# A change to a kernel

A Trainium2 kernel in raw Bass. Each change is traced through the code before it is run; then its result is given, and at the end why.

## The inputs

From the reference program:

~~~python
kernel_name = 'mk_xattn_ffn_d1_seqx_r4_9cdcb7'
~~~

The reference program's inputs, by name, type and shape:

~~~text
x: float32 [16, 128, 1024]
ctx_4096: float32 [16, 128, 1024]
L0_ffn_gate_codes: int32 [2752, 1024]
L0_ffn_gate_scales: float32 [2752, 16]
L0_ffn_up_codes: int32 [2752, 1024]
L0_ffn_up_scales: float32 [2752, 16]
L0_ffn_down_codes: int32 [1024, 2752]
L0_ffn_down_scales: float32 [1024, 43]
~~~

## The kernel

This version passes the check below. Parts that the changes do not touch are left out, as marked.

~~~python
from contextlib import ExitStack
import concourse.bass as bass
from concourse import mybir
F32 = mybir.dt.float32
F32R = mybir.dt.float32r
I32 = mybir.dt.int32
BF16 = mybir.dt.bfloat16
ALU = mybir.AluOpType
ACT = mybir.ActivationFunctionType
AX = mybir.AxisListType
P = 128
HEADS = 8
BLOCK = 64
EPS = 1e-5
WIDE = 512
XS = 4
LR = 4
LINES = [(0.30380716919898987, 1.1266502141952515), (0.1301555633544922, 0.12570476531982422),
         (0.09966795146465302, 0.014562471769750118), (0.09105003625154495, 0.0),
         (0.08134990185499191, -0.0017696022987365723), (0.09180294722318649, -0.02929653413593769),
         (0.12190717458724976, -0.16882604360580444), (0.2770431637763977, -1.2163453102111816)]
CENTRE = 7.0
class Batch:
    def __init__(self, p, j):
        self.n = p * XS + j
        self.xslot, self.xround = j % XS, p + j // XS
        self.slot, self.round = j % 2, p * (XS // 2) + j // 2
class Steps:
    def __init__(self, sem):
        self.sem, self.base, self.local = sem, 0, 0
    def mark(self, ins):
        ins.then_inc(self.sem, 1)
        self.local += 1
        return self.base + self.local
    def enter(self, p, per, first=0):
        start = self.base + self.local - first * per
        self.base, self.local, self.start, self.per = p * per + start, 0, start, per
    def leave(self, end):
        assert self.local == self.per, (self.local, self.per)
        self.base, self.local = self.start + end * self.per, 0
def wait(eng, sem, value):
    if not (isinstance(value, int) and value <= 0):
        eng.wait_ge(sem, value)
def xattn_ffn(nc, x, ctx, gu_codes, gu_scales, d_codes, d_scales, out):
    B, C, N = x.shape
    T = B * C
    GU = gu_codes.shape[0]
    KT = d_codes.shape[0]
    HT = N // P
    TB = T // WIDE
    TT = T // P
    HALF = P // 2
    QT = WIDE // P
    FULL = KT - 1
    ITEM = HT * P
    assert C == P and ITEM == N and GU == 2 * FULL + 1 and N == 2 * WIDE and T == TB * WIDE
    assert QT == XS and B % XS == 0 and B >= 2 * XS and FULL % 2 == 1 and TB == 4
    NI = GU + KT
    x1_dram = nc.dram_tensor("x1_scratch", (B, P, N), F32).ap()
    wd_dram = nc.dram_tensor("wd_scratch", (KT, P, N), F32).ap()
    inter_dram = nc.dram_tensor("inter_scratch", (TT, P, KT, P), F32).ap()
    with ExitStack() as st:
        def sb(name, shape, dt):
            return st.enter_context(nc.sbuf_tensor(name, shape, dt))
        def sem(name):
            return st.enter_context(nc.semaphore(name))
        R1 = sb("R1", [P, 2 * HT * T], F32R)
        R2 = sb("R2", [P, 8 * ITEM], F32R)
        F = sb("F", [P, 15 * N], F32)
        ident = sb("ident", [P, P], F32)
        headmask = sb("headmask", [P, P], F32)
        headsel = sb("headsel", [P, HEADS], F32)
        halfneg = sb("halfneg", [P, 1], F32)
        one = sb("one", [P, 1], F32)
        bn = sb("bn", [P, 2, 6], F32)
        bn2 = sb("bn2", [P, 2, 6], F32)
        mv = sb("mv", [P, 2], F32)
        mv2 = sb("mv2", [P, 2], F32)
        veps = sb("veps", [P, 1], F32)
        veps2 = sb("veps2", [P, 1], F32)
        rstd = sb("rstd", [P, 1], F32)
        rstd2 = sb("rstd2", [P, 1], F32)
        nmr = sb("nmr", [P, 1], F32)
        nmr2 = sb("nmr2", [P, 1], F32)
        nkmax = sb("nkmax", [P, 1], F32)
# ... lines 86 to 89 left out
        banks = [st.enter_context(nc.psum_tensor(f"bank{i}", [P, 2, WIDE], F32)) for i in range(4)]
        xh, xl = [R1[:, :].rearrange("p (b q t n) -> p b q t n", b=TB, q=2, t=HT)[:, :, q] for q in range(2)]
        wgu = R2[:, :].rearrange("p (s q g n) -> p s q g n", s=2, q=2, g=2)
        def f(i, n=1):
            return F[:, i * N:(i + n) * N]
# ... lines 95 to 104 left out
        expq = [f(4), f(11)]
        expk, expkT, ctxT, rdenw, x2 = f(5), f(6), f(7), f(8), f(10)
        pCtxT, pAttn, pX2T = [banks[i][:, :, :].rearrange("p a n -> p (a n)") for i in (0, 2, 3)]
        pRdenT, pExpkT = pAttn, pCtxT
        pDen = banks[1][:, 0, 0:HT * HEADS]
        pKV = banks[1][:, 1, 0:P]
        HW = KT * WIDE
        IT = KT * P
        wdh, wdl = [R1[:, 0:2 * HW].rearrange("p (k q n) -> p k q n", k=KT, q=2)[:, :, q] for q in range(2)]
        WB = 2 * HT * WIDE // (2 * WIDE)
        ih = [R2[:, 0:IT], R1[:, 2 * HW:2 * HW + IT]]
        il = [R1[:, 2 * HW + IT:2 * HW + 2 * IT], R1[:, 2 * HW + 2 * IT:2 * HW + 3 * IT]]
        FS = 15
# ... lines 118 to 126 left out
        GROUPS = [(0, 4), (4, 8), (8, 12), (12, FS), (FS, FS + 2), (FS + 2, FS + 4), (FS + 4, FS + 6), (FS + 6, KT)]
# ... lines 128 to 130 left out
        x1_free = [sem(f"x1_free{s}") for s in range(2)]
# ... lines 132 to 135 left out
        expk_turned, expkT_ready = sem("expk_turned"), sem("expkT_ready")
        den_done, rden_ready, rdenw_ready = sem("den_done"), sem("rden_ready"), sem("rdenw_ready")
        rksum_ready, rden_turned = sem("rksum_ready"), sem("rden_turned")
        kv_done, kvs_ready, softq_ready = sem("kv_done"), sem("kvs_ready"), sem("softq_ready")
        attn_done, x1_ready, x2_ready = sem("attn_done"), sem("x1_ready"), sem("x2_ready")
        x2_turned, xh_ready, xl_ready = sem("x2_turned"), sem("xh_ready"), sem("xl_ready")
        codes_in = [sem(f"codes_in{s}") for s in range(2)]
        scales_in = [sem(f"scales_in{s}") for s in range(2)]
        code7_ready, line_ready, lines_merged = sem("code7_ready"), sem("line_ready"), sem("lines_merged")
        w_ready, wh_ready, wl_ready = sem("w_ready"), sem("wh_ready"), sem("wl_ready")
        wd_stored = [sem(f"wd_stored{s}") for s in range(2)]
        gate_done, up_done, silu_ready = sem("gate_done"), sem("up_done"), sem("silu_ready")
        blocks_done = sem("blocks_done")
# ... lines 149 to 161 left out
        NCONST = 3
        LOOPS = B // XS - 1
        PAIRS = FULL // 2
        TILES = 2 * TT
        def batch(p, k, d):
            if isinstance(p, int) and not 0 <= p * XS + k - d < B:
                return None
            return Batch(p, k - d)
        def mixer(engine, turn, stages, before=None, after=None, first=0):
            for k in range(first, XS):
                turn(0, k)
            with engine.Fori(0, LOOPS) as p:
                if before:
                    before(p)
                for k in range(XS, 2 * XS):
                    turn(p, k)
            if after:
                after()
            for k in range(XS, XS + stages - 1):
                turn(LOOPS, k)
        def tokens_of(v, b):
            cols = slice(b.xslot * P, (b.xslot + 1) * P)
            if isinstance(b.n, int):
                return v[:, b.xround, :, cols]
            return v[:, bass.ds(b.xround, 1), :, cols].rearrange("p o t n -> p (o t) n")
        block = st.enter_context(nc.Block())
        @block.sync
        def _(sp):
            def load_codes(n, slot, src):
                sp.dma_start(codes[slot], src).then_inc(codes_in[slot], 16)
            def load_scales(n, slot, src):
                sp.dma_start(scales[slot], src.unsqueeze(1).to_broadcast([2, BLOCK, ITEM])).then_inc(scales_in[slot], 16)
            def at(a, i):
                return a[i] if isinstance(i, int) else a[bass.ds(i, 1)].rearrange("o p n -> (o p) n")
            def load_item(n, slot, cod, scl, i):
                wait(sp, code7_ready, n - 1)
                load_codes(n, slot, at(cod, i))
                wait(sp, w_ready, n - 1)
                load_scales(n, slot, at(scl, i))
            def load_x(b):
                sp.dma_start(xs[b.xslot], at(x, b.n)).then_inc(x_in[b.xslot], 16)
            def load_ctx(b):
                sp.dma_start(cs[b.slot], at(ctx, b.n)).then_inc(ctx_in[b.slot], 16)
            load_item(0, 0, gu_codes, gu_scales, 0)
            load_item(1, 1, gu_codes, gu_scales, 1)
            def mixer_turn(p, k):
                b, old = batch(p, k, 0), batch(p, k, XS)
                if old:
                    sp.wait_ge(x1_ready, old.n + 1)
                if b and batch(p, k, 2):
                    load_x(b)
                    sp.wait_ge(ctx_turned, b.n - 1)
                    sp.wait_ge(expk_ready, b.n - 1)
                    load_ctx(b)
                if old:
                    sp.dma_start(at(x1_dram, old.n), x1[old.slot]).then_inc(x1_free[old.slot], 16)
            load_x(Batch(0, 0))
            load_ctx(Batch(0, 0))
            sp.wait_ge(code7_ready, 2)
            load_ctx(Batch(0, 1))
            sp.wait_ge(w_ready, 2)
            load_x(Batch(0, 1))
            sp.wait_ge(wl_ready, 2)
            mixer(sp, mixer_turn, XS)
            load_codes(2, 0, d_codes[0])
            sp.wait_ge(ctx_turned, B)
            sp.wait_ge(expk_ready, B)
            load_codes(3, 1, gu_codes[2])
            sp.wait_ge(x1_free[0], 16 + B // 2 * 16)
            sp.wait_ge(x2_ready, B - 1)
            load_scales(2, 0, d_scales[0])
            mixer_turn(LOOPS, 2 * XS - 1)
            sp.wait_ge(x1_free[1], 16 + B // 2 * 16)
            sp.wait_ge(x2_ready, B)
            load_scales(3, 1, gu_scales[2])
            def store_block(c, tb, rows=None):
                s = tb % 2
                sp.wait_ge(blocks_done, c * TB + tb + 1 + TB)
                if rows is None:
                    dst = inter_dram[tb * QT:(tb + 1) * QT, :, bass.ds(c, 1), :].rearrange("q p o n -> p (q o) n")
                    sp.dma_start(dst, inter[s].rearrange("p (q n) -> p q n", q=QT)).then_inc(inter_stored[s], 16)
                    return
                for a in range(2):
                    dst = inter_dram[tb * QT:(tb + 1) * QT, a * HALF:(a + 1) * HALF, c, :].rearrange("q p n -> p q n")
                    sp.dma_start(dst, inter[s][0:HALF, :].rearrange("p (q n) -> p q n", q=QT)).then_inc(inter_stored[s], 16)
            def store_wd(c, par):
                sp.wait_ge(w_ready, c * 3 + 3)
                sp.dma_start(at(wd_dram, c), w[par]).then_inc(wd_stored[par], 16)
            with sp.Fori(0, PAIRS) as p:
# ... lines 251 to 261 left out
            def load_stage(half, g):
                a, b = GROUPS[g]
                src = wd_dram[a:b, :, half * WIDE:(half + 1) * WIDE].rearrange("k p n -> p k n")
                if a < FS:
                    dst = F[:, a * WIDE:b * WIDE].rearrange("p (k n) -> p k n", n=WIDE)
                else:
                    r = rest[a - FS]
                    dst = R2[:, r:r + (b - a) * WIDE].bitcast(F32).rearrange("p (k n) -> p k n", n=WIDE)
                sp.dma_start(dst, src).then_inc(stage_in[g], 16)
            def load_tile(t, slot, half, cols=(0, KT)):
                g = t + half * TT
                wait(sp, il_ready, g - 1)
                a, b = cols
                dst = it[slot][:, a * P:b * P].rearrange("p (k n) -> p k n", n=P)
                src = inter_dram[t] if isinstance(t, int) else \
                    inter_dram[bass.ds(t, 1)].rearrange("o p k n -> (o p) k n")
                sp.dma_start(dst, src[:, a:b, :]).then_inc(inter_in[slot], 16)
            c = FULL - 1
            load_item(NI - 1, 0, d_codes, d_scales, KT - 1)
            store_wd(c, c % 2)
            store_block(c, 0)
            store_block(c, 1)
            sp.wait_ge(code7_ready, NI)
            sp.wait_ge(wd_stored[0], 16 * (FULL // 2 + 1))
            sp.wait_ge(wd_stored[1], 16 * (FULL // 2))
# ... lines 287 to 300 left out
            store_block(FULL, 1, HALF)
            sp.wait_ge(up_done, FULL * TB)
            load_stage(0, 4)
            load_stage(0, 5)
            store_block(FULL, 2, HALF)
            load_stage(0, 6)
            store_block(FULL, 3, HALF)
            sp.wait_ge(gate_done, TB * KT)
            load_stage(0, 7)
            for s in range(2):
# ... lines 311 to 314 left out
            def load_x1(t, slot, half):
                sp.dma_start(xo[slot], at(x1_dram, t)[:, half * WIDE:(half + 1) * WIDE]).then_inc(x1_in[slot], 16)
            def store_y(t, slot, half):
                sp.wait_ge(y_ready, t + half * TT + 1)
                sp.dma_start(at(out, t)[:, half * WIDE:(half + 1) * WIDE], yo[slot]).then_inc(y_stored[slot], 16)
            def tile_pair(q, half):
                for s in range(2):
                    t = q * 2 + s
                    load_tile(t, s, half)
                    store_y(t - 2, s, half)
                    load_x1(t, s, half)
# ... lines 326 to 342 left out
        def _(pool):
            own = Steps(pool_step)
            m = [own.mark(nc.gpsimd.memset(a, v)) for a, v in
                 ((ident[:, :], 0.0), (headmask[:, :], 1.0), (headsel[:, :], 1.0), (halfneg[:, :], -0.5), (one[:, :], 1.0))]
            pool.wait_ge(pool_step, m[-1])
            nc.gpsimd.affine_select(out=ident[:, :], in_=ident[:, :], compare_op=ALU.not_equal, fill=1.0, base=0,
                                    pattern=[[-1, P]], channel_multiplier=1).then_inc(consts_ready, 1)
            D = P // HEADS
            for a, cols in ((headmask[:, :].rearrange("p (h d) -> p h d", h=HEADS), D), (headsel[:, :].unsqueeze(2), 1)):
                k = own.mark(nc.gpsimd.affine_select(out=a, in_=a, compare_op=ALU.is_ge, fill=0.0, base=0,
                                                     pattern=[[-D, HEADS], [0, cols]], channel_multiplier=1))
                pool.wait_ge(pool_step, k)
                nc.gpsimd.affine_select(out=a, in_=a, compare_op=ALU.is_ge, fill=0.0, base=D - 1,
                                        pattern=[[D, HEADS], [0, cols]], channel_multiplier=-1).then_inc(consts_ready, 1)
            def power(src_ready, n, dst, src, ready):
                pool.wait_ge(src_ready, n + 1)
                nc.gpsimd.tensor_tensor(dst, src, halfneg[:, :], ALU.pow).then_inc(ready, 1)
            def mixer_turn(p, k):
                a, b, c = batch(p, k, 0), batch(p, k, 3), batch(p, k, 1)
                if a:
                    wait(pool, expq_ready, a.n)
                    power(veps_ready, a.n, rstd[:, :], veps[:, :], rstd_ready)
                if b:
                    wait(pool, x2_ready, b.n)
                    power(veps2_ready, b.n, rstd2[:, :], veps2[:, :], rstd2_ready)
                if c:
                    pool.wait_ge(rden_ready, c.n + 1)
                    wait(pool, rden_turned, c.n)
                    nc.gpsimd.tensor_tensor(rdenw.rearrange("p (t d) -> p t d", d=D),
                                            rden[:, :].unsqueeze(2).to_broadcast([P, HT * HEADS, D]),
                                            one[:, :].unsqueeze(2).to_broadcast([P, HT * HEADS, D]),
                                            ALU.mult).then_inc(rdenw_ready, 1)
            mixer(pool, mixer_turn, 4)
        def lines_of(act, n, s, middle=None):
            act.wait_ge(code7_ready, n + 1)
            for q in range(8):
                if q < LR:
                    wait(act, lines_merged, (n - 1) * 6 + [4, 4, 5, 6][q])
                else:
                    act.wait_ge(lines_merged, n * 6 + [1, 1, 2, 3][q - LR])
                slope, offset = LINES[q]
                nc.scalar.activation(lines[q % LR], code7[s], ACT.Copy, bias=offset, scale=slope).then_inc(line_ready, 1)
                if q == LR - 1 and middle:
                    middle()
        @block.scalar
        def _(act):
            def hi_of(n, s, c, g, par):
                act.wait_ge(w_ready, n + 1)
                wait(act, up_done, (c - 1) * TB)
                nc.scalar.activation(wgu[:, par, 0, g], w[s], ACT.Copy).then_inc(wh_ready, 1)
            def mixer_turn(p, k):
                a, b, c = batch(p, k, 0), batch(p, k, 3), batch(p, k, 2)
                if a:
                    act.wait_ge(nmr_ready, a.n + 1)
                    wait(act, attn_done, a.n - 1)
                    nc.scalar.activation(expq[a.slot], xs[a.xslot], ACT.Exp, bias=nmr[:, :], scale=rstd[:, :]).then_inc(expq_ready, 1)
                    act.wait_ge(kmax_ready, a.n + 1)
                    wait(act, expk_turned, a.n)
                    wait(act, rksum_ready, a.n)
                    nc.scalar.activation(expk, cs[a.slot], ACT.Exp, bias=nkmax[:, :], accum_out=ksum[:, :]).then_inc(expk_ready, 1)
                if b:
                    act.wait_ge(x2_turned, b.n + 1)
                    nc.scalar.copy(tokens_of(xh, b), pX2T.rearrange("p (t n) -> p t n", t=HT)).then_inc(xh_ready, 1)
                if a:
                    act.wait_ge(ctx_turned, a.n + 1)
                    wait(act, kv_done, a.n)
                    nc.scalar.copy(ctxT, pCtxT).then_inc(ctxT_ready, 1)
                    act.wait_ge(expk_turned, a.n + 1)
                    nc.scalar.copy(expkT, pExpkT).then_inc(expkT_ready, 1)
                if c:
                    act.wait_ge(nmr2_ready, c.n + 1)
                    nc.scalar.activation(x2, x1[c.slot], ACT.Identity, bias=nmr2[:, :], scale=rstd2[:, :]).then_inc(x2_ready, 1)
            lines_of(act, 0, 0)
            lines_of(act, 1, 1, lambda: hi_of(0, 0, 0, 0, 0))
            hi_of(1, 1, 0, 1, 0)
            mixer(act, mixer_turn, 2)
            def silu_of(c, tb):
                act.wait_ge(gate_done, c * TB + tb + 1)
                act.wait_ge(blocks_done, c * TB + tb - 1 + TB)
                nc.scalar.activation(silu[tb % 2], banks[tb][:, 0, :], ACT.Silu).then_inc(silu_ready, 1)
            def chunk_pair(p, first=0):
                for j in range(2):
                    c = p * 2 + j
# ... lines 426 to 435 left out
            def last_turns():
                mixer_turn(LOOPS, XS + 1)
                mixer_turn(LOOPS, XS + 2)
# ... lines 439 to 453 left out
            def last_block(tb):
                s = tb % 2
                act.wait_ge(gate_done, FULL * TB + tb + 1)
                act.wait_ge(blocks_done, FULL * TB + tb - 1 + TB)
                nc.scalar.activation(silu[s][0:HALF, :], banks[tb][0:HALF, 0, :], ACT.Silu).then_inc(silu_ready, 1)
                act.wait_ge(inter_stored[s], 16 * (2 * FULL + 2 * (tb // 2)))
                nc.scalar.copy(inter[s][0:HALF, :], banks[tb][HALF:P, 0, :]).then_inc(up_copied, 1)
            def split_weights(half, a=0, b=KT):
                for k in range(a, b):
                    for g, first_last in enumerate(GROUPS):
                        if first_last[0] == k:
                            act.wait_ge(stage_in[g], 16 * (half + 1))
                    if half:
                        act.wait_ge(down_step, KT * (TT - 1) + k + 1)
                    nc.scalar.copy(wdh[:, k, :], stage[k]).then_inc(wdh_ready, 1)
            def split_tile(g, slot, uses):
                act.wait_ge(inter_in[slot], uses)
                wait(act, down_step, (g - 1) * KT)
                nc.scalar.copy(ih[slot], it[slot]).then_inc(ih_ready, 1)
            last_block(0)
# ... lines 474 to 477 left out
            act.wait_ge(inter_in[0], 16)
            act.wait_ge(up_done, FULL * TB)
            nc.scalar.copy(ih[0][:, 0:FS * P], it[0][:, 0:FS * P]).then_inc(ih_first, 1)
            last_block(3)
# ... lines 482 to 497 left out
        @block.vector
        def _(dve):
            own = Steps(dve_step)
            def after(token):
                dve.wait_ge(dve_step, token)
            for i in range(TB):
                nc.vector.memset(bn[:, 0, i:i + 1], 0.0).then_inc(blocks_done, 1)
            for s in range(2):
                nc.vector.memset(bn[:, 1, s:s + 1], 0.0).then_inc(x1_free[s], 16)
            def centre(n, s):
                dve.wait_ge(codes_in[s], centre_round(n))
                nc.vector.tensor_scalar(code7[s], codes[s], CENTRE, None, ALU.subtract).then_inc(code7_ready, 1)
            def centre_round(n):
                return 16 * (n // 2 + 1)
            def merge(n, s, round_, middle=None, w_free=None):
                at = lambda q: lines[q % LR]
                vt = nc.vector
                dve.wait_ge(line_ready, n * 8 + 2)
                vt.scalar_tensor_tensor(low, at(0), 0.0, at(1), ALU.min, ALU.min).then_inc(lines_merged, 1)
                for q in (2, 3):
                    dve.wait_ge(line_ready, n * 8 + q + 1)
                    dve.wait_ge(lines_merged, n * 6 + q - 1)
                    vt.tensor_tensor(low, low, at(q), ALU.min).then_inc(lines_merged, 1)
                if middle:
                    middle()
                dve.wait_ge(line_ready, n * 8 + 6)
                vt.tensor_tensor(high, at(4), at(5), ALU.max).then_inc(lines_merged, 1)
                for q in (6, 7):
                    dve.wait_ge(line_ready, n * 8 + q + 1)
                    dve.wait_ge(lines_merged, n * 6 + q - 2)
                    vt.tensor_tensor(high, high, at(q), ALU.max).then_inc(lines_merged, 1)
                if w_free:
                    dve.wait_ge(*w_free)
                dve.wait_ge(lines_merged, n * 6 + 6)
                after(own.mark(vt.scalar_tensor_tensor(w[s], high, 0.0, low, ALU.max, ALU.add)))
                dve.wait_ge(scales_in[s], round_)
                vt.tensor_tensor(w[s], w[s], scales[s], ALU.mult).then_inc(w_ready, 1)
            def lo_of(m, s, g, par):
                dve.wait_ge(wh_ready, m + 1)
                nc.vector.tensor_tensor(wgu[:, par, 1, g], w[s], wgu[:, par, 0, g].bitcast(F32), ALU.subtract).then_inc(wl_ready, 1)
            centre(0, 0)
            merge(0, 0, 16, lambda: centre(1, 1))
            def first_lo():
                dve.wait_ge(w_ready, 1)
                lo_of(0, 0, 0, 0)
            merge(1, 1, 16, first_lo)
            def stats(src, bn_, mv_, veps_, ready):
                for i in range(2):
                    nc.vector.bn_stats(bn_[:, i, :], src[:, i * WIDE:(i + 1) * WIDE])
                dve.drain()
                after(own.mark(nc.vector.bn_aggr(mv_[:, :], bn_[:, :, :].rearrange("p a n -> p (a n)"))))
                nc.vector.tensor_scalar(veps_[:, :], mv_[:, 1:2], EPS, None, ALU.add).then_inc(ready, 1)
            def mixer_turn(p, k):
                a, b, c, d, e = [batch(p, k, i) for i in range(5)]
                if a:
                    dve.wait_ge(x_in[a.xslot], (a.xround + 1) * 16)
                    stats(xs[a.xslot], bn, mv, veps, veps_ready)
                if d:
                    dve.wait_ge(attn_done, d.n + 1)
                    dve.wait_ge(x1_free[d.slot], (d.round + 1) * 16)
                    nc.vector.tensor_tensor(x1[d.slot], xs[d.xslot], pAttn, ALU.add).then_inc(x1_ready, 1)
                    dve.wait_ge(x1_ready, d.n + 1)
                    stats(x1[d.slot], bn2, mv2, veps2, veps2_ready)
                if a:
                    dve.wait_ge(rstd_ready, a.n + 1)
                    nc.vector.scalar_tensor_tensor(nmr[:, :], mv[:, 0:1], -1.0, rstd[:, :], ALU.mult, ALU.mult).then_inc(nmr_ready, 1)
                if c:
                    dve.wait_ge(kv_done, c.n + 1)
                    dve.wait_ge(rksum_ready, c.n + 1)
                    nc.vector.scalar_tensor_tensor(kvs[:, :], pKV, rksum[c.slot][:, :], headmask[:, :], ALU.mult, ALU.mult).then_inc(kvs_ready, 1)
                if b:
                    dve.wait_ge(expk_ready, b.n + 1)
                    nc.vector.reciprocal(rksum[b.slot][:, :], ksum[:, :]).then_inc(rksum_ready, 1)
                if c:
                    dve.wait_ge(rden_turned, c.n + 1)
                    nc.vector.tensor_tensor(expq[c.slot], expq[c.slot], pRdenT, ALU.mult).then_inc(softq_ready, 1)
                if a:
                    dve.wait_ge(ctx_in[a.slot], (a.round + 1) * 16)
                    nc.vector.tensor_reduce(nkmax[:, :], cs[a.slot], AX.X, ALU.max, negate=True).then_inc(kmax_ready, 1)
                if d:
                    dve.wait_ge(rstd2_ready, d.n + 1)
                    nc.vector.scalar_tensor_tensor(nmr2[:, :], mv2[:, 0:1], -1.0, rstd2[:, :], ALU.mult, ALU.mult).then_inc(nmr2_ready, 1)
                if e:
                    dve.wait_ge(xh_ready, e.n + 1)
                    h, l = (tokens_of(v, e) for v in (xh, xl))
                    nc.vector.tensor_tensor(l, pX2T.rearrange("p (t n) -> p t n", t=HT), h.bitcast(F32), ALU.subtract).then_inc(xl_ready, 1)
                if b:
                    dve.wait_ge(den_done, b.n + 1)
                    nc.vector.reciprocal(rden[:, :], pDen).then_inc(rden_ready, 1)
            dve.wait_ge(consts_ready, NCONST)
            mixer_turn(0, 0)
            dve.wait_ge(w_ready, 2)
            lo_of(1, 1, 1, 0)
            mixer(dve, mixer_turn, 3, lambda p: own.enter(p, XS * 2), lambda: own.leave(LOOPS), first=1)
            def block_out(c, tb):
                dve.wait_ge(silu_ready, c * TB + tb + 1)
                dve.wait_ge(up_done, c * TB + tb + 1)
                wait(dve, inter_stored[tb % 2], c * 32 + 16 * (tb // 2))
                nc.vector.tensor_tensor(inter[tb % 2], silu[tb % 2], banks[tb][:, 1, :], ALU.mult).then_inc(blocks_done, 1)
            centre(2, 0)
            mixer_turn(LOOPS, XS + 2)
            def chunk_pair(p):
                for j in range(2):
                    c = p * 2 + j
                    n = p * 6 + 2 + 3 * j
                    def centre_in(k, s):
                        dve.wait_ge(codes_in[s], p * 48 + 16 * (k // 2 + 1))
                        nc.vector.tensor_scalar(code7[s], codes[s], CENTRE, None, ALU.subtract).then_inc(code7_ready, 1)
                    def round_in(k):
                        return p * 48 + 16 * (k // 2 + 1)
                    k = 2 + 3 * j
                    def start():
                        if isinstance(n, int) and n == 2:
                            mixer_turn(LOOPS, XS + 3)
                        centre_in(k + 1, 1 - j)
# ... lines 613 to 616 left out
                    def middle():
                        dve.wait_ge(w_ready, n + 2)
                        lo_of(c * 2 + 2, 1 - j, 0, 1 - j)
                        centre_in(k + 3, 1 - j)
                    merge(n + 2, j, round_in(k + 2), middle, (wd_stored[j], p * 16 + 16))
                    dve.wait_ge(w_ready, n + 3)
                    lo_of(c * 2 + 3, j, 1, 1 - j)
                    block_out(c, 2)
# ... lines 625 to 631 left out
            def centre_last(n, s):
                dve.wait_ge(codes_in[s], 16 * (n // 2 + 1))
                nc.vector.tensor_scalar(code7[s], codes[s], CENTRE, None, ALU.subtract).then_inc(code7_ready, 1)
            merge(NI - 3, 0, 16 * ((NI - 3) // 2 + 1), lambda: centre_last(NI - 2, 1))
            block_out(c, 0)
            merge(NI - 2, 1, 16 * ((NI - 2) // 2 + 1), lambda: centre_last(NI - 1, 0))
            dve.wait_ge(w_ready, NI - 1)
            lo_of(2 * FULL, 1, 0, 1)
            block_out(c, 1)
# ... lines 641 to 643 left out
            def last_block(tb):
                s = tb % 2
                dve.wait_ge(silu_ready, FULL * TB + tb + 1)
                dve.wait_ge(up_copied, tb + 1)
                nc.vector.tensor_tensor(inter[s][0:HALF, :], inter[s][0:HALF, :], silu[s][0:HALF, :], ALU.mult).then_inc(blocks_done, 1)
            def split_weights(half, a=0, b=KT):
                for k in range(a, b):
                    dve.wait_ge(wdh_ready, half * KT + k + 1)
                    nc.vector.tensor_tensor(wdl[:, k, :], stage[k], wdh[:, k, :].bitcast(F32), ALU.subtract).then_inc(wdl_ready, 1)
            def lo_of_tile(slot, a=0, b=FULL):
                cols = slice(a * P, b * P)
                return nc.vector.tensor_tensor(il[slot][:, cols], it[slot][:, cols], ih[slot].bitcast(F32)[:, cols], ALU.subtract)
            def lo_last(slot):
                h = ih[slot].bitcast(F32)
                nc.vector.tensor_tensor(ih[slot][HALF:P, FULL * P:], it[slot][HALF:P, FULL * P:], h[HALF:P, FULL * P:],
                                        ALU.subtract).then_inc(il_ready, 1)
            def split_tile(g, slot):
                dve.wait_ge(ih_ready, g + 1)
                lo_of_tile(slot)
                lo_last(slot)
            def tile_out(g, slot, uses):
                dve.wait_ge(down_step, (g + 1) * KT)
                dve.wait_ge(x1_in[slot], uses)
                wait(dve, y_stored[slot], uses - 16)
                nc.vector.tensor_tensor(yo[slot], xo[slot], banks[slot][:, 0, :], ALU.add).then_inc(y_ready, 1)
# ... lines 669 to 699 left out
        def _(pe):
            def turn_tiles(dst, src):
                for t in range(HT):
                    i = pe.transpose(dst[:, t * P:(t + 1) * P], src[:, t * P:(t + 1) * P], ident[:, :])
                return i
            def mixer_turn(p, k):
                a, b, c = [batch(p, k, i) for i in range(3)]
                if a:
                    pe.wait_ge(ctx_in[a.slot], (a.round + 1) * 16)
                    wait(pe, expkT_ready, a.n)
                    turn_tiles(pCtxT, cs[a.slot]).then_inc(ctx_turned, 1)
                if b:
                    pe.wait_ge(rdenw_ready, b.n + 1)
                    wait(pe, x1_ready, b.n)
                    turn_tiles(pRdenT, rdenw).then_inc(rden_turned, 1)
                if a:
                    pe.wait_ge(expq_ready, a.n + 1)
                    wait(pe, rden_ready, a.n)
                    for t in range(HT):
                        i = pe.matmul(pDen[:, t * HEADS:(t + 1) * HEADS], expq[a.slot][:, t * P:(t + 1) * P], headsel[:, :],
                                      start=True, stop=True)
                    i.then_inc(den_done, 1)
                    pe.wait_ge(expk_ready, a.n + 1)
                    pe.wait_ge(ctxT_ready, a.n + 1)
                    turn_tiles(pExpkT, expk).then_inc(expk_turned, 1)
                if b:
                    pe.wait_ge(kvs_ready, b.n + 1)
                    pe.wait_ge(softq_ready, b.n + 1)
                    for h in range(2):
                        i = pe.matmul(pAttn[:, h * WIDE:(h + 1) * WIDE], kvs[:, :], expq[b.slot][:, h * WIDE:(h + 1) * WIDE],
                                      start=True, stop=True)
                    i.then_inc(attn_done, 1)
                if a:
                    pe.wait_ge(expkT_ready, a.n + 1)
                    wait(pe, kvs_ready, a.n)
                    for t in range(HT):
                        i = pe.matmul(pKV, expkT[:, t * P:(t + 1) * P], ctxT[:, t * P:(t + 1) * P],
                                      start=(t == 0), stop=(t == HT - 1))
                    i.then_inc(kv_done, 1)
                if c:
                    pe.wait_ge(x2_ready, c.n + 1)
                    wait(pe, xl_ready, c.n)
                    turn_tiles(pX2T, x2).then_inc(x2_turned, 1)
            pe.wait_ge(consts_ready, NCONST)
            mixer(pe, mixer_turn, 2)
            def products(dst, par, g, tb):
                for t in range(HT):
                    hi, lo = (wgu[:, par, q, g, t * P:(t + 1) * P] for q in range(2))
                    pe.matmul(dst, hi, xh[:, tb, t, :], start=(t == 0), stop=False)
                    pe.matmul(dst, hi, xl[:, tb, t, :], start=False, stop=False)
                    i = pe.matmul(dst, lo, xh[:, tb, t, :], start=False, stop=(t == HT - 1))
                return i
            def gate(c, par, tb):
                pe.wait_ge(blocks_done, c * TB + tb + 1)
                if tb == 0:
                    pe.wait_ge(wl_ready, c * 2 + 1)
                products(banks[tb][:, 0, :], par, 0, tb).then_inc(gate_done, 1)
            def up(c, par, tb):
                if tb == 0:
                    pe.wait_ge(wl_ready, c * 2 + 2)
                products(banks[tb][:, 1, :], par, 1, tb).then_inc(up_done, 1)
            def chunk(c, par, first=0):
                for tb in range(first, TB):
                    gate(c, par, tb)
                    up(c, par, tb)
            pe.wait_ge(xl_ready, QT)
            pe.wait_ge(expkT_ready, B)
            gate(0, 0, 0)
            mixer_turn(LOOPS, XS + 1)
            up(0, 0, 0)
            pe.wait_ge(rden_ready, B)
            pe.wait_ge(kvs_ready, B)
            pe.wait_ge(x1_ready, B)
            pe.wait_ge(xl_ready, B)
# ... lines 774 to 777 left out
            for tb in range(TB):
                pe.wait_ge(blocks_done, FULL * TB + tb + 1)
                pe.wait_ge(wl_ready, GU)
                products(banks[tb][:, 0, :], 1, 0, tb).then_inc(gate_done, 1)
            def tile(g, slot, half, first=False, k0=0):
                pe.wait_ge(il_ready, g + 1)
                wait(pe, y_ready, g - 1)
                dst = banks[slot][:, 0, :]
                for k in range(k0, KT):
# ... lines 787 to 793 left out
                    else:
                        pe.matmul(dst, h, wdh[:, k, :], start=False, stop=False)
                        i = pe.matmul(dst, h, wdl[:, k, :], start=False, stop=True)
                    i.then_inc(down_step, k0 + 1 if k == k0 else 1)
            def first_part(t):
                dst, h, l = banks[t][:, 0, :], ih[t], il[t]
                pe.wait_ge(blocks_done, FULL * TB + TB + t + 1)
                pe.wait_ge(ih_first, t + 1)
                for k in range(FS):
                    if t == 0:
                        pe.wait_ge(wdl_ready, k + 1)
                    pe.matmul(dst, h[:, k * P:(k + 1) * P], wdh[:, k, :], start=(k == 0), stop=False)
                    pe.matmul(dst, h[:, k * P:(k + 1) * P], wdl[:, k, :], start=False, stop=False)
                pe.wait_ge(il_first, t + 1)
                for k in range(FS):
                    pe.matmul(dst, l[:, k * P:(k + 1) * P], wdh[:, k, :], start=False, stop=False)
# ... lines 810 to 821 left out
def kernel(x, ctx_4096, L0_ffn_gate_codes, L0_ffn_gate_scales, L0_ffn_up_codes, L0_ffn_up_scales,
# ... lines 823 to 827 left out
    I, H = L0_ffn_gate_codes.shape
    full, half = I // P, I % P
    def turned(codes, scales, a, b):
        c = np.asarray(codes)[a:b].T.reshape(H // P, P, b - a).transpose(1, 0, 2)
        s = np.asarray(scales)[a:b].T.reshape(H // P, 2, b - a).transpose(1, 0, 2)
        return c, s
# ... lines 834 to 843 left out
    dc, ds = np.asarray(L0_ffn_down_codes).T, np.asarray(L0_ffn_down_scales).T
# ... lines 845 to 850 left out
    for name, a in arrays.items():
        ins[f"in_{name}"] = np.ascontiguousarray(a)
        args.append(nc.dram_tensor(f"in_{name}", a.shape, mybir.dt.from_np(a.dtype), kind="ExternalInput").ap())
    out = nc.dram_tensor("out_y", x.shape, F32, kind="ExternalOutput").ap()
# ... lines 855 to 858 left out
~~~

## The check

Each version is built for the chip and then run in the instruction-level simulator with its race detector on. The run must end, and the outputs must be finite and agree with the reference within bounds. A version can fail by a data race, a semaphore race, a deadlock, NaN or inf, wrong values, a read of memory that it has not written, or a refusal by the build. The simulator fills memory that was never written with NaN and refuses most reads of bytes that still belong to an earlier tile.

## Change 1, to the kernel above

~~~diff
--- before.py
+++ after.py
@@ -64,6 +64,8 @@
             return st.enter_context(nc.sbuf_tensor(name, shape, dt))
         def sem(name):
             return st.enter_context(nc.semaphore(name))
+        with nc.sbuf_tensor("early1", [P, 2 * HT * T], F32) as early1, nc.sbuf_tensor("early2", [P, 8 * ITEM], F32) as early2:
+            pass
         R1 = sb("R1", [P, 2 * HT * T], F32R)
         R2 = sb("R2", [P, 8 * ITEM], F32R)
         F = sb("F", [P, 15 * N], F32)
@@ -76,6 +78,7 @@
         bn2 = sb("bn2", [P, 2, 6], F32)
         mv = sb("mv", [P, 2], F32)
         mv2 = sb("mv2", [P, 2], F32)
+        credit = sb("credit", [P, 16], F32)
         veps = sb("veps", [P, 1], F32)
         veps2 = sb("veps2", [P, 1], F32)
         rstd = sb("rstd", [P, 1], F32)
@@ -108,6 +111,15 @@
         pRdenT, pExpkT = pAttn, pCtxT
         pDen = banks[1][:, 0, 0:HT * HEADS]
         pKV = banks[1][:, 1, 0:P]
+        SLICES = B // XS
+        SL = N // SLICES
+        assert 4 * N <= 2 * HT * WIDE and 7 * 2 * SL + SL <= 4 * ITEM
+        at0 = 3 * 2 * HT * WIDE
+        fcodes = early1[:, at0:at0 + 2 * N].bitcast(I32).rearrange("p (i n) -> p i n", i=2)
+        fscales = early1[:, at0 + 2 * N:at0 + 4 * N].rearrange("p (i n) -> p i n", i=2)
+        small = [early2[:, 4 * ITEM + i * 2 * SL:4 * ITEM + (i + 1) * 2 * SL].rearrange("p (i n) -> p i n", i=2) for i in range(7)]
+        flines, flow, fhigh, fw = small[0:LR], small[LR], small[LR + 1], small[LR + 2]
+        fcode7 = early2[:, 4 * ITEM + 14 * SL:4 * ITEM + 15 * SL].bitcast(BF16).rearrange("p (i n) -> p i n", i=2)
         HW = KT * WIDE
         IT = KT * P
         wdh, wdl = [R1[:, 0:2 * HW].rearrange("p (k q n) -> p k q n", k=KT, q=2)[:, :, q] for q in range(2)]
@@ -139,6 +151,9 @@
         kv_done, kvs_ready, softq_ready = sem("kv_done"), sem("kvs_ready"), sem("softq_ready")
         attn_done, x1_ready, x2_ready = sem("attn_done"), sem("x1_ready"), sem("x2_ready")
         x2_turned, xh_ready, xl_ready = sem("x2_turned"), sem("xh_ready"), sem("xl_ready")
+        fcodes_in, fscales_in, fcode7_ready = sem("fcodes_in"), sem("fscales_in"), sem("fcode7_ready")
+        fline_ready, fmerged, fsum_ready = sem("fline_ready"), sem("fmerged"), sem("fsum_ready")
+        fw_ready, fwh_ready, fwl_ready = sem("fw_ready"), sem("fwh_ready"), sem("fwl_ready")
         codes_in = [sem(f"codes_in{s}") for s in range(2)]
         scales_in = [sem(f"scales_in{s}") for s in range(2)]
         code7_ready, line_ready, lines_merged = sem("code7_ready"), sem("line_ready"), sem("lines_merged")
@@ -167,8 +182,8 @@
             if isinstance(p, int) and not 0 <= p * XS + k - d < B:
                 return None
             return Batch(p, k - d)
-        def mixer(engine, turn, stages, before=None, after=None, first=0):
-            for k in range(first, XS):
+        def mixer(engine, turn, stages, before=None, after=None):
+            for k in range(XS):
                 turn(0, k)
             with engine.Fori(0, LOOPS) as p:
                 if before:
@@ -184,6 +199,11 @@
             if isinstance(b.n, int):
                 return v[:, b.xround, :, cols]
             return v[:, bass.ds(b.xround, 1), :, cols].rearrange("p o t n -> p (o t) n")
+        def slice_at(p, k):
+            g = p + k // XS
+            return (None if isinstance(g, int) and g >= SLICES else g), k % XS
+        def columns(v, g):
+            return v[:, :, g * SL:(g + 1) * SL] if isinstance(g, int) else v[:, :, bass.ds(g * SL, SL)]
         block = st.enter_context(nc.Block())
         @block.sync
         def _(sp):
@@ -202,8 +222,6 @@
                 sp.dma_start(xs[b.xslot], at(x, b.n)).then_inc(x_in[b.xslot], 16)
             def load_ctx(b):
                 sp.dma_start(cs[b.slot], at(ctx, b.n)).then_inc(ctx_in[b.slot], 16)
-            load_item(0, 0, gu_codes, gu_scales, 0)
-            load_item(1, 1, gu_codes, gu_scales, 1)
             def mixer_turn(p, k):
                 b, old = batch(p, k, 0), batch(p, k, XS)
                 if old:
@@ -217,11 +235,11 @@
                     sp.dma_start(at(x1_dram, old.n), x1[old.slot]).then_inc(x1_free[old.slot], 16)
             load_x(Batch(0, 0))
             load_ctx(Batch(0, 0))
-            sp.wait_ge(code7_ready, 2)
+            sp.dma_start(fcodes, gu_codes[0:2].rearrange("i p n -> p i n")).then_inc(fcodes_in, 16)
+            load_x(Batch(0, 1))
             load_ctx(Batch(0, 1))
-            sp.wait_ge(w_ready, 2)
-            load_x(Batch(0, 1))
-            sp.wait_ge(wl_ready, 2)
+            for i in range(2):
+                sp.dma_start(fscales[:, i, :], gu_scales[i].unsqueeze(1).to_broadcast([2, BLOCK, ITEM])).then_inc(fscales_in, 16)
             mixer(sp, mixer_turn, XS)
             load_codes(2, 0, d_codes[0])
             sp.wait_ge(ctx_turned, B)
@@ -359,12 +377,26 @@
                 nc.gpsimd.tensor_tensor(dst, src, halfneg[:, :], ALU.pow).then_inc(ready, 1)
             def mixer_turn(p, k):
                 a, b, c = batch(p, k, 0), batch(p, k, 3), batch(p, k, 1)
+                g, j = slice_at(p, k)
                 if a:
                     wait(pool, expq_ready, a.n)
                     power(veps_ready, a.n, rstd[:, :], veps[:, :], rstd_ready)
+                if g is not None and j == XS - 1:
+                    pool.wait_ge(fmerged, g * 6 + 6)
+                    wait(pool, fwh_ready, g)
+                    nc.gpsimd.tensor_tensor(fw, fhigh, flow, ALU.add).then_inc(fsum_ready, 1)
                 if b:
                     wait(pool, x2_ready, b.n)
                     power(veps2_ready, b.n, rstd2[:, :], veps2[:, :], rstd2_ready)
+                if g is not None and j == XS - 1:
+                    pool.wait_ge(fscales_in, 32)
+                    pool.wait_ge(fsum_ready, g + 1)
+                    nc.gpsimd.tensor_tensor(fw, fw, columns(fscales, g), ALU.mult).then_inc(fw_ready, 1)
+                if j == 0 and not (isinstance(p, int) and p * XS + k == 0):
+                    h = p + k // XS - 1
+                    pool.wait_ge(fwh_ready, h + 1)
+                    nc.gpsimd.tensor_tensor(columns(wgu[:, 0, 1], h), fw, columns(wgu[:, 0, 0], h).bitcast(F32),
+                                            ALU.subtract).then_inc(fwl_ready, 1)
                 if c:
                     pool.wait_ge(rden_ready, c.n + 1)
                     wait(pool, rden_turned, c.n)
@@ -390,8 +422,18 @@
                 act.wait_ge(w_ready, n + 1)
                 wait(act, up_done, (c - 1) * TB)
                 nc.scalar.activation(wgu[:, par, 0, g], w[s], ACT.Copy).then_inc(wh_ready, 1)
+            def flines_of(g, qs):
+                if 0 in qs:
+                    act.wait_ge(fcodes_in, 16)
+                    nc.scalar.activation(fcode7, columns(fcodes, g), ACT.Copy, bias=-CENTRE).then_inc(fcode7_ready, 1)
+                act.wait_ge(fcode7_ready, g + 1)
+                for q in qs:
+                    wait(act, fmerged, (g - 1) * 6 + [4, 4, 5, 6][q] if q < LR else g * 6 + [1, 1, 2, 3][q - LR])
+                    slope, offset = LINES[q]
+                    nc.scalar.activation(flines[q % LR], fcode7, ACT.Copy, bias=offset, scale=slope).then_inc(fline_ready, 1)
             def mixer_turn(p, k):
                 a, b, c = batch(p, k, 0), batch(p, k, 3), batch(p, k, 2)
+                g, j = slice_at(p, k)
                 if a:
                     act.wait_ge(nmr_ready, a.n + 1)
                     wait(act, attn_done, a.n - 1)
@@ -400,6 +442,8 @@
                     wait(act, expk_turned, a.n)
                     wait(act, rksum_ready, a.n)
                     nc.scalar.activation(expk, cs[a.slot], ACT.Exp, bias=nkmax[:, :], accum_out=ksum[:, :]).then_inc(expk_ready, 1)
+                if g is not None and j == XS - 1:
+                    act.wait_ge(fw_ready, g + 1)
                 if b:
                     act.wait_ge(x2_turned, b.n + 1)
                     nc.scalar.copy(tokens_of(xh, b), pX2T.rearrange("p (t n) -> p t n", t=HT)).then_inc(xh_ready, 1)
@@ -412,9 +456,12 @@
                 if c:
                     act.wait_ge(nmr2_ready, c.n + 1)
                     nc.scalar.activation(x2, x1[c.slot], ACT.Identity, bias=nmr2[:, :], scale=rstd2[:, :]).then_inc(x2_ready, 1)
-            lines_of(act, 0, 0)
-            lines_of(act, 1, 1, lambda: hi_of(0, 0, 0, 0, 0))
-            hi_of(1, 1, 0, 1, 0)
+                if g is not None and j == 0:
+                    flines_of(g, range(LR))
+                if g is not None and j == 1:
+                    flines_of(g, range(LR, 8))
+                if g is not None and j == XS - 1:
+                    nc.scalar.activation(columns(wgu[:, 0, 0], g), fw, ACT.Copy).then_inc(fwh_ready, 1)
             mixer(act, mixer_turn, 2)
             def silu_of(c, tb):
                 act.wait_ge(gate_done, c * TB + tb + 1)
@@ -501,9 +548,9 @@
             def after(token):
                 dve.wait_ge(dve_step, token)
             for i in range(TB):
-                nc.vector.memset(bn[:, 0, i:i + 1], 0.0).then_inc(blocks_done, 1)
+                nc.vector.memset(credit[:, i:i + 1], 0.0).then_inc(blocks_done, 1)
             for s in range(2):
-                nc.vector.memset(bn[:, 1, s:s + 1], 0.0).then_inc(x1_free[s], 16)
+                nc.vector.memset(credit[:, TB + s:TB + s + 1], 0.0).then_inc(x1_free[s], 16)
             def centre(n, s):
                 dve.wait_ge(codes_in[s], centre_round(n))
                 nc.vector.tensor_scalar(code7[s], codes[s], CENTRE, None, ALU.subtract).then_inc(code7_ready, 1)
@@ -535,29 +582,41 @@
             def lo_of(m, s, g, par):
                 dve.wait_ge(wh_ready, m + 1)
                 nc.vector.tensor_tensor(wgu[:, par, 1, g], w[s], wgu[:, par, 0, g].bitcast(F32), ALU.subtract).then_inc(wl_ready, 1)
-            centre(0, 0)
-            merge(0, 0, 16, lambda: centre(1, 1))
-            def first_lo():
-                dve.wait_ge(w_ready, 1)
-                lo_of(0, 0, 0, 0)
-            merge(1, 1, 16, first_lo)
+            for i, (count, n) in enumerate(((code7_ready, 2), (line_ready, 16), (lines_merged, 12), (w_ready, 2), (wh_ready, 2),
+                                            (wl_ready, 2), (codes_in[0], 16), (codes_in[1], 16), (scales_in[0], 16), (scales_in[1], 16))):
+                nc.vector.memset(credit[:, TB + 2 + i:TB + 3 + i], 0.0).then_inc(count, n)
             def stats(src, bn_, mv_, veps_, ready):
                 for i in range(2):
                     nc.vector.bn_stats(bn_[:, i, :], src[:, i * WIDE:(i + 1) * WIDE])
                 dve.drain()
                 after(own.mark(nc.vector.bn_aggr(mv_[:, :], bn_[:, :, :].rearrange("p a n -> p (a n)"))))
                 nc.vector.tensor_scalar(veps_[:, :], mv_[:, 1:2], EPS, None, ALU.add).then_inc(ready, 1)
+            def fmerge(g, j, i):
+                if g is None or j not in (1, 2):
+                    return
+                dst, op = (flow, ALU.min) if j == 1 else (fhigh, ALU.max)
+                dve.wait_ge(fline_ready, g * 8 + (j - 1) * LR + i + 2)
+                if i == 0:
+                    wait(dve, fsum_ready, g)
+                    m = nc.vector.scalar_tensor_tensor(dst, flines[0], 0.0, flines[1], op, op)
+                else:
+                    dve.wait_ge(fmerged, g * 6 + (j - 1) * 3 + i)
+                    m = nc.vector.tensor_tensor(dst, dst, flines[i + 1], op)
+                m.then_inc(fmerged, 1)
             def mixer_turn(p, k):
                 a, b, c, d, e = [batch(p, k, i) for i in range(5)]
+                g, j = slice_at(p, k)
                 if a:
                     dve.wait_ge(x_in[a.xslot], (a.xround + 1) * 16)
                     stats(xs[a.xslot], bn, mv, veps, veps_ready)
+                fmerge(g, j, 0)
                 if d:
                     dve.wait_ge(attn_done, d.n + 1)
                     dve.wait_ge(x1_free[d.slot], (d.round + 1) * 16)
                     nc.vector.tensor_tensor(x1[d.slot], xs[d.xslot], pAttn, ALU.add).then_inc(x1_ready, 1)
                     dve.wait_ge(x1_ready, d.n + 1)
                     stats(x1[d.slot], bn2, mv2, veps2, veps2_ready)
+                fmerge(g, j, 1)
                 if a:
                     dve.wait_ge(rstd_ready, a.n + 1)
                     nc.vector.scalar_tensor_tensor(nmr[:, :], mv[:, 0:1], -1.0, rstd[:, :], ALU.mult, ALU.mult).then_inc(nmr_ready, 1)
@@ -571,6 +630,7 @@
                 if c:
                     dve.wait_ge(rden_turned, c.n + 1)
                     nc.vector.tensor_tensor(expq[c.slot], expq[c.slot], pRdenT, ALU.mult).then_inc(softq_ready, 1)
+                fmerge(g, j, 2)
                 if a:
                     dve.wait_ge(ctx_in[a.slot], (a.round + 1) * 16)
                     nc.vector.tensor_reduce(nkmax[:, :], cs[a.slot], AX.X, ALU.max, negate=True).then_inc(kmax_ready, 1)
@@ -585,10 +645,7 @@
                     dve.wait_ge(den_done, b.n + 1)
                     nc.vector.reciprocal(rden[:, :], pDen).then_inc(rden_ready, 1)
             dve.wait_ge(consts_ready, NCONST)
-            mixer_turn(0, 0)
-            dve.wait_ge(w_ready, 2)
-            lo_of(1, 1, 1, 0)
-            mixer(dve, mixer_turn, 3, lambda p: own.enter(p, XS * 2), lambda: own.leave(LOOPS), first=1)
+            mixer(dve, mixer_turn, 3, lambda p: own.enter(p, XS * 2), lambda: own.leave(LOOPS))
             def block_out(c, tb):
                 dve.wait_ge(silu_ready, c * TB + tb + 1)
                 dve.wait_ge(up_done, c * TB + tb + 1)
@@ -764,6 +821,7 @@
                     up(c, par, tb)
             pe.wait_ge(xl_ready, QT)
             pe.wait_ge(expkT_ready, B)
+            pe.wait_ge(fwl_ready, SLICES)
             gate(0, 0, 0)
             mixer_turn(LOOPS, XS + 1)
             up(0, 0, 0)
~~~

### Trace

1. The diff in order.
   - `early1`, `early2`: F32 tensors opened and closed before `R1`, `R2`.
   - `credit` [P,16] F32.
   - Views `fcodes`, `fscales` (early1), `small`, `flines`, `flow`, `fhigh`, `fw`, `fcode7` (early2).
   - Nine new semaphores.
   - `mixer` loses `first`; `slice_at`, `columns` added.
   - Sync: the two `load_item` calls and three waits go; one codes DMA (`fcodes_in`) and two scales DMAs (`fscales_in`) come.
   - Pool: add, multiply and subtract per slice (`fsum_ready`, `fw_ready`, `fwl_ready`).
   - Scalar: `flines_of` (`fcode7_ready`, `fline_ready`), a wait on `fw_ready`, a copy into `wgu` (`fwh_ready`); the `lines_of`/`hi_of` prologue goes.
   - Vector: memsets go to `credit`, ten credit memsets replace the prologue, three `fmerge` calls per turn (`fmerged`), and turn 0 rejoins the mixer.
   - Tensor: a wait for `fwl_ready` at SLICES.

2. Sizes. P=128, N=1024, HT=8, TB=4, WIDE=512 give T=2048, B=16, LOOPS=3, SLICES=4, SL=256. In `early1`, at0=24576, which is the xh half of token block 3, 4096 elements, exactly 2N+2N. In `early2` the scratch starts at 4096, the `par` 1 half of `wgu`, and takes 3840 of 4096 elements. If the early tensors get the addresses of R1 and R2, as the arithmetic intends, the views stay inside their halves.

3. Space. R1 131072, R2 32768 and F 61440 bytes sum to 225280; 224 KiB is 229376. The printed small tensors add about 1.2 KB, `credit` 64 bytes. Lines 86 to 89 are left out, so the total cannot be formed; the growth is 64 bytes.

4. Can `xh` of batches 12..15 overwrite `fscales` before slice 3 has read it? The copy for batch 12 is at scalar turn 15 (`b` is k-3), and `act.wait_ge(fw_ready, g + 1)` with g=3 stands just before it. The multiply that raises `fw_ready` is the last read of `fscales`. `fcodes` was read for the last time by the same scalar queue at turn 12. Closed by that wait.

5. Is `fw` safe between slices? The add of slice g waits `fwh_ready` at g, the multiply waits `fsum_ready` at g+1, and the subtract waits `fwh_ready` at h+1, which lies behind `fw_ready`. The Trainium skill's GPSIMD page warns that consecutive Pool instructions are no barrier between cores; here each core reads only its own partitions, and waits are present too. `flow` and `fhigh` are rewritten only after `wait(dve, fsum_ready, g)`. The reuse of `flines` has waits of [4,4,5,6] and [1,1,2,3], matching merge i reading slots 0,1, then 2, then 3. These hold.

6. Credits. The memsets set `code7_ready` 2, `line_ready` 16, `lines_merged` 12, `w_ready` 2, `wh_ready` 2, `wl_ready` 2, and 16 on each codes and scales semaphore. These equal what items 0 and 1 raised. The `credit` columns run 0..15 of 16. No count is lost.

7. Do the slice waits fit the skew between the engines' turns? On scalar, `a, b, c = batch(p, k, 0), batch(p, k, 3), batch(p, k, 2)`: turn k does x2 of batch k-2 under `act.wait_ge(nmr2_ready, c.n + 1)`. On vector, `d` is batch k-3, so batch n gets its `nmr2` at vector turn n+3. Scalar turn k therefore waits in its `if c` part for vector turn k+1. That was already so; the new question is what vector turn k+1 now waits for before its `nmr2`.

8. Slice 0.
   - Scalar turn 0 has no `c`, so `flines_of(0, range(LR))` runs and `fline_ready` reaches 4.
   - Vector turn 1 needs 2, 3, 4: met.
   - Scalar turn 1 has c = batch -1, none; its lines 4..7 wait `fmerged` 1,1,2,3 from vector turn 1 and take `fline_ready` to 8.
   - Vector turn 2 needs 6, 7, 8: met.
   - Scalar turn 2 waits `nmr2_ready` 1, from vector turn 3, whose j=3 makes `fmerge` return at once.
   - Pool turn 3 has `fmerged` 6 and goes on; `veps2` of batch 0 comes from vector turn 3 ahead of its `nmr2`.
   - Scalar turn 3 waits `nmr2_ready` 2, from vector turn 4, where j=0 and `fmerge` again returns.
   
   Slice 0 passes only because its first two scalar turns have no `c`.

9. First trip of the loop, p=0, k=4 on scalar: `slice_at` gives g=1, j=0. The order inside the turn is the Exp instructions, `xh`, `ctxT`, `expkT`, then `if c:` with c = batch 2, waiting `nmr2_ready` >= 3. Only after that comes `if g is not None and j == 0: flines_of(g, range(LR))`. Until then `fline_ready` stays at 8.

10. Vector turn 5, p=0, k=5: g=1, j=1, d = batch 2. This is the only turn that raises `nmr2_ready` from 2 to 3, near its end. Before it, right after the statistics of batch 5, stands `fmerge(g, j, 0)`, with `dve.wait_ge(fline_ready, g * 8 + (j - 1) * LR + i + 2)`, that is 8+0+0+2 = 10.

11. Can anything else supply either count? `fline_ready` is raised only in `flines_of`, on the scalar queue; `nmr2_ready` only in the vector mixer turn. The credit memsets include neither. Vector turn 4 raises `nmr2_ready` for batch 1, giving 2, not 3. In the loop p is a register, so `batch` returns a batch and neither condition drops out. The PSUM page of the Trainium skill makes the ScalarE and VectorE queues strict FIFO, so neither engine can pass its blocked wait. Scalar waits for `nmr2_ready` 3 and vector for `fline_ready` 10: a closed cycle.

12. Remaining places. At j=1 the same shape recurs: scalar turn 5 waits for `nmr2` of vector turn 6, which waits for lines 4..7 at the end of scalar turn 5. `pe.wait_ge(fwl_ready, SLICES)` is never reached with four slices done. Parts of `chunk_pair` are left out, but they come after this point.

13. The cycle of steps 9 to 11 follows from printed waits alone and holds on every schedule, at the first turn of the first loop trip. Nothing earlier was found to race. The smaller risk is that the builder objects to the use of tensors already closed, which the printed lines do not decide. The forecast is that the run stops with the scalar and vector engines waiting on each other.

Verdict before the run: it deadlocks (chance of passing: 3 in 100).

### Result

The version deadlocked.

~~~text
DeadlockException: Deadlock detected!
simulate(): machine quiescent with 24 timeline(s) still parked — deadlock:
  core 0 I-1833: parked on SemWait { wait: SyncWait { sync_type: semaphore, id: 139, ant_name: Some("fline_ready"), wait_mode: sem_ge_reg, wait_value: None, wait_reg: Some("DVE_tmp_1830") }, receive_overhead_ns: 11 }
  core 0 I-3274: parked on SemWait { wait: SyncWait { sync_type: semaphore, id: 131, ant_name: Some("x1_ready"), wait_mode: sem_ge_reg, wait_value: None, wait_reg: Some("PE_tmp_3271") }, receive_overhead_ns: 29 }
  core 0 I-4957: parked on SemWait { wait: SyncWait { sync_type: semaphore, id: 131, ant_name: Some("x1_ready"), wait_mode: sem_ge_reg, wait_value: None, wait_reg: Some("SP_tmp_84") }, receive_overhead_ns: 0 }
[cut]
~~~

## Trying a fix

The cut message parks vector on `fline_ready`, the tensor and sync queues on `x1_ready`; register values are not printed. Steps 9 to 11 name the right late call, but not all of the cycle. In tensor turn 4, b is batch 3: `wait(pe, x1_ready, b.n)` needs 3, ahead of the `expk_turned` increment. Count 3 comes from vector turn 5, behind `fmerge(g, j, 0)`, which needs `fline_ready` 10. Scalar turn 4 would already stop at `act.wait_ge(expk_turned, a.n + 1)`, before `nmr2_ready`. The change's `flines_of` at the turn's end sets this off; j=1 repeats it. Both calls must precede the `expkT` wait, not merely `if c:`. Directly after the Exp pair, every earlier wait needs no vector turn later than the scalar's own.

~~~diff
--- before.py
+++ after.py
@@ -443,4 +443,8 @@
                     wait(act, rksum_ready, a.n)
                     nc.scalar.activation(expk, cs[a.slot], ACT.Exp, bias=nkmax[:, :], accum_out=ksum[:, :]).then_inc(expk_ready, 1)
+                if g is not None and j == 0:
+                    flines_of(g, range(LR))
+                if g is not None and j == 1:
+                    flines_of(g, range(LR, 8))
                 if g is not None and j == XS - 1:
                     act.wait_ge(fw_ready, g + 1)
@@ -457,8 +461,4 @@
                     act.wait_ge(nmr2_ready, c.n + 1)
                     nc.scalar.activation(x2, x1[c.slot], ACT.Identity, bias=nmr2[:, :], scale=rstd2[:, :]).then_inc(x2_ready, 1)
-                if g is not None and j == 0:
-                    flines_of(g, range(LR))
-                if g is not None and j == 1:
-                    flines_of(g, range(LR, 8))
                 if g is not None and j == XS - 1:
                     nc.scalar.activation(columns(wgu[:, 0, 0], g), fw, ACT.Copy).then_inc(fwh_ready, 1)
~~~

At j=0 the lines wait only for merges of the previous slice. At j=1 they need three merges that vector finishes before `kmax_ready`, already awaited by the Exp. Thus `fmerge` gets its lines before it holds up `x1_ready` or `nmr2_ready`. Counts and space are unchanged. The `fw_ready` and `fwh_ready` waits close no cycle by recount. The remaining risk is a race or wrong value after the first loop trip, especially around the reused early tensors and left-out chunk code. Chance of passing: 77 in 100.

The patched version passed the check.

The run confirms that the ring is gone and no race or wrong value took its place in the simulator; the patched version was not run on a chip. The patch cures by order and gives up nothing of the change. "Both calls must precede the `expkT` wait" holds only while the first `fmerge` stands above the `x1_ready` increment; with it below that, but merges still above `nmr2`, the calls must precede `if c:`. Moving all the merges below `nmr2` is another way, not run. "Wait only for merges" omits `fcodes_in` and `fcode7_ready`.

## Why change 1 failed

An in-order queue delays a producer by every wait ahead of it. The rule comes from the code's waits and the PSUM page, which gives strict FIFO queues to ScalarE and VectorE and keeps TensorE's matmuls in program order. Before the change, `lines_of` and `merge` for items 0 and 1 finished ahead of the pipelined loop, so no mixer wait stood before them. A chip would hang too (not run).

The trace in hindsight. The outcome was right, but the link named was not the one met first. Steps 9 and 10 decided it.

Step 11, "Scalar waits for `nmr2_ready` 3", is false for this stop: by the code's order the scalar engine is held earlier in its turn, at `expk_turned`; its own wait is not among the printed lines of the message. The nmr2 ring is genuine but lies behind. The forecast in step 13, "the scalar and vector engines waiting on each other", is false in the same way: vector waits for scalar, scalar for tensor, and tensor for vector.

Step 8, "passes only because its first two scalar turns have no `c`", is false: in tensor turn 1 `wait(pe, x1_ready, b.n)` has b.n = 0 and is skipped as well.

The j = 1 recurrence in step 12 is removed in the patched version by the same move. The build gave no refusal over the closed tensors, settling the doubt in step 13.

To carry over. When work is slipped into a software-pipelined loop, follow each new wait through every wait ahead of its producer on that producer's in-order queue, third engines included, in the filling turns as well as in the first trip where all stages are live.
